# A change to a kernel

A Trainium2 kernel in raw Bass for eight cores. Each change is traced through the code before it is run; then its result is given, and at the end why.

## The inputs

From the reference program:

~~~python
kernel_name = 'mk_vit_tower_cls_d2_tok_img512_r4_559c61'
~~~

The reference program's inputs, by name, type and shape, before any split over the cores:

~~~text
x: float32 [8, 32, 32, 29]
cls_tok: float32 [1, 1, 128]
L0_tok_W: float32 [29, 128]
L0_attn_Wq: float32 [128, 512]
L0_attn_Wk: float32 [128, 512]
L0_attn_Wv: float32 [128, 1024]
L0_attn_Wo: float32 [1024, 128]
L0_attn_bo: float32 [128]
L0_attn_gamma: float32 [128]
L0_attn_beta: float32 [128]
L0_ffn_W_q: float32 [128, 1024]
L0_ffn_keys: float32 [8, 64, 2, 64]
L0_ffn_down_embed: float32 [16384, 128]
L0_ffn_up_embed: float32 [16384, 128]
L1_attn_kernel: float32 [3, 128, 128]
L1_ffn_r_w1: float32 [128, 32]
L1_ffn_r_b1: float32 [32]
L1_ffn_r_w2: float32 [32, 3]
L1_ffn_r_b2: float32 [3]
L1_ffn_wq0: float32 [128, 128]
L1_ffn_wk0: float32 [128, 128]
L1_ffn_wv0: float32 [128, 128]
L1_ffn_wo0: float32 [128, 128]
L1_ffn_wq1: float32 [128, 128]
L1_ffn_wk1: float32 [128, 64]
L1_ffn_wv1: float32 [128, 64]
L1_ffn_wo1: float32 [128, 128]
L1_ffn_wq2: float32 [128, 128]
L1_ffn_wk2: float32 [128, 16]
L1_ffn_wv2: float32 [128, 16]
L1_ffn_wo2: float32 [128, 128]
~~~

## The kernel

This version passes the check below. Parts that the changes do not touch are left out, as marked.

~~~python
import math
from contextlib import ExitStack
import numpy as np
import concourse.bass as bass
from concourse import mybir
FP32 = mybir.dt.float32
I32 = mybir.dt.int32
FR = mybir.dt.float32r
ALU = mybir.AluOpType
ACT = mybir.ActivationFunctionType
AX = mybir.AxisListType.X
CORES = 8
IMAGES = 2
SEQ = 1025
F = 29
D = 128
H0, K0 = 8, 64
NE_HEADS, NKEYS, DKEY, TOPK = 8, 64, 64, 16
H1, K1 = 8, 16
KV_OPTS = (8, 4, 1)
RH = D // 4
T = 114
NT = 9
SP = T * NT
CH = 342
NC = SP // CH
LAST = SEQ - (NT - 1) * T
BANK = 512
RUN = [TOPK // (i + 1) for i in range(TOPK)]
START = [sum(RUN[:i]) for i in range(TOPK)]
NCAND = sum(RUN)
SINGLES = next(i for i in range(TOPK) if RUN[i] == 1)
REMOVED = -3.0e38
UNITS = H0 * NT
CHUNKS = H0 * NC
STREAM = IMAGES * UNITS
ALL_CHUNKS = IMAGES * CHUNKS
RANK0 = 2048
LN_EPS = 1e-5
POST_EPS = 1e-6
MASKED = -1.0e9
TOKENS_SLOT = UNITS - NT
LOOK_SLOT = UNITS + 18
LAST_SLOTS = 12
STATS_SLOT = 11
RSTD_SLOT = STATS_SLOT + NT
NORM_SLOT = 50
SETUP_SLOTS = (37, 38, 40, 41, 46, 47)
HIDDEN_STEP = 3
PAIR_SLOTS = (1, 2, 4)
MOVES = 6
WHOLE_HEADS = range(H0, IMAGES * H0)
SIM_SLOTS = (0, 3, 5)
LOOK_PERIOD = 18
LOOK_STEPS = ((1, 1, 2, 4, 4, 5, 7, 8, 8, 9, 12, 17),
              (6, 6, 7, 10, 10, 11, 14, 16, 17, 18, 21, 25),
              (13, 13, 14, 15, 15, 16, 20, 21, 21, 23, 27, 29))
POOL_STEPS = ((5, 6, 10, 14), (11, 12, 19, 22), (16, 17, 25, 27))
EXP_SLOTS = (7, 13, 18)
def sim_slot(n):
    return LOOK_SLOT + NT * (n // 3) + SIM_SLOTS[n % 3]
def tile_start(t):
    return LOOK_SLOT + LOOK_PERIOD * (t // 3)
def look_steps(slot):
    return [(t, step) for step in range(12) for t in range(NT) if tile_start(t) + LOOK_STEPS[t % 3][step] == slot]
def pool_steps(slot):
    return [(t, step) for step in (3, 2, 0, 1) for t in range(NT) if tile_start(t) + POOL_STEPS[t % 3][step] == slot]
def look_exps(slot):
    return [t for t in range(NT) if tile_start(t) + EXP_SLOTS[t % 3] == slot]
def lookahead_jobs():
    jobs = [(-1, 0, "p", 0, c) for c in range(NC)] + [(-1, 0, "m", 0, c) for c in range(4)]
    for s in range(STREAM + LAST_SLOTS):
        head, r = s // NT, s % NT
        second = 1 if s < UNITS else 2
        if s >= 9 and (s - 9) % 3 == 0 and (s - 9) // 3 < ALL_CHUNKS:
            jobs.append((s, 0, "o", (s - 9) // 3 // NC, (s - 9) // 3))
        if head + 1 < IMAGES * H0:
            if r in PAIR_SLOTS:
                jobs.append((s, 0, "p", head + 1, PAIR_SLOTS.index(r)))
            if r in (6, 7, 8):
                jobs.append((s, second, "v", head + 1, r - 6))
        if s < NC:
            jobs.append((s, second, "v", 0, s))
        if s in SETUP_SLOTS:
            jobs.append((s, 2, "w", 0, SETUP_SLOTS.index(s)))
        if s == TOKENS_SLOT:
            jobs += [(s, second, "t", 0, c) for c in range(NC)]
        if 0 <= s - (LOOK_SLOT - 4) < NC:
            jobs.append((s, second, "x", 0, s - (LOOK_SLOT - 4)))
        if s == LOOK_SLOT - 1:
            jobs.append((s, second, "d", 0, 0))
        jobs += [(s, second, "s", 0, n) for n in range(2 * NT) if sim_slot(n) == s]
    return jobs
JOBS = lookahead_jobs()
FIRST_JOBS = sum(job[0] < 0 for job in JOBS)
def ring_items():
    def maxima(stage):
        p, c = stage // NC, stage % NC
        units = [(g * NT + t) * 2 + j for g in (2 * p, 2 * p + 1) for t in range(3 * c, 3 * c + 3) for j in range(2)]
        return [("max", n, part) for n in units for part in range(NC)]
    items = [(-1,) + item for item in maxima(0)]
    for stage in range(STAGES2):
        after = maxima(stage + 1) if stage + 1 < STAGES2 else []
        slot = NT * stage - 1
        items += [(slot,) + item for item in after[:AHEAD]]
        items += [(slot, "shift", g, stage % NC) for g in (2 * (stage // NC), 2 * (stage // NC) + 1)]
        later = after[AHEAD:]
        items += [(NT * stage + k * NT // len(later),) + item for k, item in enumerate(later)]
    items += [(min(NT * (n + 1) + 2, QUADS + 1), "sum", n, 0) for n in range(STAGES2)]
    items += [(min(NT * (n + 1) + 3, QUADS + 1), "norm", n, 0) for n in range(STAGES2)]
    items += [(min(NT * (NC + c + 1) + 4, QUADS + 1), "out", c, 0) for c in range(NC)]
    return sorted(items, key=lambda item: item[0])
AHEAD = 4
STAGES2 = 2 * NC
PASS1 = 4 * NT * 2
QUADS = 2 * NC * NT
RING = ring_items()
BUILDS = [(kind, g, c) for g in range(4) for kind in "qk" for c in range(NC)]
BUILD_BANKS = 5
def through_ring(*item):
    return 1 + next(r for r in range(len(RING)) if RING[r][1:] == item)
def items_at(slot):
    return [r for r, item in enumerate(RING) if item[0] == slot]
def jobs_at(slot, place):
    return [i for i, job in enumerate(JOBS) if job[:2] == (slot, place)]
def splits_before(i):
    return sum(is_split(job) for job in JOBS[:i])
def is_split(job):
    return job[2] == "p" or (job[2] == "v" and job[3] not in WHOLE_HEADS)
def projections_before(i):
    return sum(job[2] in "pv" for job in JOBS[:i])
def split_units(n):
    return sum(u // NT not in WHOLE_HEADS for u in range(n))
def splits_through(kind, head):
    return splits_before(last_job(kind, head)) + 1
def last_job(kind, head):
    return max(i for i, job in enumerate(JOBS) if job[2:4] == (kind, head))
def job_bank(i):
    return i if i < FIRST_JOBS else 7
def vit_kernel(nc, x, cls_tok, W, Wq, Wk, Wv, Wo, bo, gamma, beta, W_q, keys, down, up, qkv,
               r_w1, r_b1, r_w2, r_b2, wq, wk, wv, wo, pe, out):
    ctx = ExitStack()
    with ctx:
        def sb(name, shape, dt=FP32):
            return ctx.enter_context(nc.sbuf_tensor(name, shape, dt))
        def signal(name):
            return ctx.enter_context(nc.semaphore(name))
        ps = ctx.enter_context(nc.psum_tensor("ps", [128, 8 * BANK], FP32))
        def banks(first, n, p, w):
            return ps[0:p, first * BANK:(first + n) * BANK].rearrange("p (n w) -> p n w", n=n)[:, :, 0:w]
        ident = sb("ident", [128, 128])
        sum_row = sb("sum_row", [128, 128])
        marks = sb("marks", [128, 3, 2, K1])
        mark = sb("mark", [128, 3])
        q_sign = sb("q_sign", [128, 1])
        k_sign = sb("k_sign", [128, 1])
        ones1 = sb("ones1", [1, 128])
        rank_i = sb("rank_i", [T, NT], I32)
        rank = sb("rank", [T, NT])
        base_ = sb("base", [128, NT, D])
        base = base_[0:T, :, :]
        w_tok = sb("w_tok", [F, D])
        w_kq0 = sb("w_kq0", [D, H0, 2 * K0])
        w_vo = sb("w_vo", [D, H0, D])
        w_o0 = sb("w_o0", [D, H0, D])
        bo_t = sb("bo_t", [T, D])
        gamma_t = sb("gamma_t", [T, D])
        beta_t = sb("beta_t", [T, D])
        w_sim = sb("w_sim", [D, 2 * NE_HEADS * NKEYS])
        w_down = sb("w_down", [D, NCAND])
        w_up = sb("w_up", [NCAND, D])
        w_a1 = sb("w_a1", [D, 3, D])
        rw1 = sb("rw1", [D, RH])
        rb1 = sb("rb1", [RH, 1])
        rw2 = sb("rw2", [RH, 3])
        rb2 = sb("rb2", [1, 3])
        routes = sb("routes", [128, 3 * 3 * D + 3 * 2 * D])
        w_all = routes[:, 0:9 * D].rearrange("p (i n) -> p i n", i=3)
        wo_all = routes[:, 9 * D:15 * D].rearrange("p (i g n) -> p i g n", i=3, g=2)
        look_q = routes[:, 0:NE_HEADS * 2 * DKEY]
        look_keysT = routes[:, NE_HEADS * 2 * DKEY:NE_HEADS * (2 * DKEY + NKEYS)]
        prob_first = routes[0:T, 0:4 * NE_HEADS * NCAND].rearrange("p (r h c) -> p r h c", r=4, h=NE_HEADS)
        chosen = sb("chosen", [128, 3 * D + 2 * H1 * 4 * K1])
        w_sel = chosen[:, 0:3 * D]
        w_thrice = chosen[:, 3 * D:].rearrange("p (n h r c) -> p n h r c", n=2, h=H1, r=4)
        xnT_look = chosen[:, 0:SP]
        look_qT = chosen[:, 0:NE_HEADS * 2 * DKEY]
        wo_sel = sb("wo_sel", [128, 2, D])
        xin = sb("xin", [T, NT, F])
        h = sb("h", [T, NT, D])
        h_new = sb("h_new", [T, NT, D])
        xn = sb("xn", [T, NT, D])
        xnT = sb("xnT", [D, SP])
        y = sb("y", [T, NT, D])
        stats = sb("stats", [T, NT, 6])
        mv = sb("mv", [T, NT, 2])
        rst = sb("rst", [T, 4, NT])
        mv_h = sb("mv_h", [T, NT, 2])
        rst_h = sb("rst_h", [T, 1, NT])
        mv_y = sb("mv_y", [T, NT, 2])
        rst_y = sb("rst_y", [T, 1, NT])
        rings = sb("rings", [T, 6, SP])
        ring = rings[:, 0:3, :]
        mring = rings[:, 3:6, :]
        xinT = ring[0:F, 0, :]
        small = sb("small", [128, 64])
        token_sums = sb("token_sums", [128, 2, 3])
        rowmax = sb("rowmax", [T, UNITS])
        rowsum = sb("rowsum", [T, UNITS])
        rrec = sb("rrec", [T, UNITS])
        stage = sb("stage", [128, 2048])
        oT = sb("oT", [D, 2, CH])
        WIDE = 17424
        arena_words = WIDE + 2 * NT * CH + 4 + 560
        arena = nc.lookup_mloc(sb("arena", [128, arena_words])).addr
        def place(name, word, shape, dt=FP32):
            word = (word + 7) // 8 * 8
            words = (math.prod(shape[1:]) + 7) // 8 * 8
            assert word + words <= arena_words
            return nc.alloc_sbuf_tensor_at(name, shape, dt, offset=arena + 4 * word), word + words
        big, o = place("big", 0, [128, WIDE])
        q_high, o = place("q_high", 0, [128, 2, SP], FR)
        q_rest, o = place("q_rest", o, [128, 2, SP], FR)
        k_both, o = place("k_both", o, [128, 2, SP], FR)
        kq_rest, o = place("kq_rest", o, [128, SP], FR)
        kq_high = nc.alloc_sbuf_tensor_at("kq_high", [128, SP], FR, offset=nc.lookup_mloc(base_).addr)
        w_vT = chosen[:, 0:H0 * D].rearrange("p (h n) -> p h n", h=H0)
        at_v = o
        v_high, o = place("v_high", o, [T, 2, NT, D], FR)
        v_whole, _ = place("v_whole", at_v, [T, 2, NT, D])
        value_sb, _ = place("value_sb", o, [T, 2, 3, D])
        v_rest, o = place("v_rest", o, [T, 2, NT, D], FR)
        at_pt = o
        pt_high, o = place("pt_high", o, [T, 2, NT * CH], FR)
        pt_whole, _ = place("pt_whole", at_pt, [T, 2, NT * CH])
        pt_rest, o = place("pt_rest", o, [T, 2, NT * CH], FR)
        q1T = big[:, 0:SP]
        k1T = big[:, SP:2 * SP]
        w_qT = chosen[:, 0:D]
        v1 = big[0:T, 2 * SP:2 * SP + NT * D].rearrange("p (t n) -> p t n", t=NT)
        o = 2 * SP + NT * D
        pt1 = big[0:T, o:o + 2 * SP].rearrange("p (r k q) -> p r k q", r=2, k=NT)
        o = 0
        v2 = big[0:T, o:o + NT * 256].rearrange("p (t h c) -> p t h c", t=NT, h=H1)
        o += NT * 256
        o2T = big[:, o:o + 2 * SP].rearrange("p (g s) -> p g s", g=2)
        o += 2 * SP
        p2 = big[0:T, o:o + 8 * CH].rearrange("p (r j q) -> p r j q", r=4, j=2)
        o = max(o + 8 * CH, 2 * SP + NT * D + 4 * SP)
        q_even, o = place("q_even", o, [T, 4, SP], FR)
        q_odd = nc.alloc_sbuf_tensor_at("q_odd", [T, 4, SP], FR, offset=nc.lookup_mloc(rings).addr)
        q_head = (q_even, q_odd)
        head_rows = (slice(0, 64), slice(64, T))
        k4, o = place("k4", o, [128, 4, SP], FR)
        free_later = o
        qk_high, o = place("qk_high", o, [128, 2, SP], FR)
        mpad, o = place("mpad", o, [T, 4, NT, 128])
        prob_second, o = place("prob_second", free_later, [T, 4, NE_HEADS, NCAND])
        top = sb("top", [T, 2, 2, NE_HEADS, TOPK])
        sims = sb("sims", [T, 2, NE_HEADS * NKEYS])
        cand = stage[0:T, 0:2 * NE_HEADS * NCAND].rearrange("p (r h c) -> p r h c", r=2, h=NE_HEADS)
        left = stage[0:T, 2 * NE_HEADS * NCAND:4 * NE_HEADS * NCAND].rearrange("p (r h c) -> p r h c", r=2, h=NE_HEADS)
        best = sb("best", [T, 2, NE_HEADS, TOPK])
        look_sum = sb("look_sum", [T, 2, NE_HEADS])
# ... lines 265 to 268 left out
        def prob_of(n):
            return (prob_first if n < NT else prob_second)[:, n % 4, :, :]
# ... lines 271 to 286 left out
        STAGES = ("first", "lookup", "second", "argmin", "last")
# ... lines 288 to 376 left out
        NLOAD = [0]
        NLATE = [0]
        LOOKS = 2 * NT
# ... lines 380 to 385 left out
            def load_image(b):
                xb = xs[b, :, :]
                sp.dma_start(xin[1:T, 0, :], xb[0:T - 1, :]).then_inc(x_loaded, 16)
                sp.dma_start(xin[:, 1:NT - 1, :], xb[T - 1:T * (NT - 1) - 1, :]
                             .rearrange("(t p) f -> p t f", p=T)).then_inc(x_loaded, 16)
                sp.dma_start(xin[0:LAST, NT - 1, :], xb[T * (NT - 1) - 1:SEQ - 1, :]).then_inc(x_loaded, 16)
# ... lines 392 to 395 left out
            def load(dst, src):
                NLOAD[0] += 16
                sp.dma_start(dst, src).then_inc(loaded, 16)
# ... lines 399 to 402 left out
            def load_late(dst, src):
                NLATE[0] += 16
                sp.dma_start(dst, src).then_inc(late_loaded, 16)
# ... lines 406 to 422 left out
            def move_parts(head):
                low, high = slice(0, K0), slice(K0, 2 * K0)
                sp.wait_ge(rest_done, splits_before(last_job("p", head)) + 1)
                if head >= 2:
                    sp.wait_ge(score_ps, NT * (head - 1))
                for dst, rows, src, from_rows in ((k_both, low, kq_high, low), (k_both, high, kq_rest, low),
                                                  (q_high, low, kq_high, high), (q_high, high, kq_high, high),
                                                  (q_rest, low, kq_rest, high), (q_rest, high, kq_rest, high)):
                    sp.dma_start(dst[rows, head % 2, :].bitcast(FP32),
                                 src[from_rows, :].bitcast(FP32)).then_inc(moved, 16)
            for head in range(IMAGES * H0):
                move_parts(head)
            def load_routes():
                sp.wait_ge(routes_free, 1)
                for i, nkv in enumerate(KV_OPTS):
                    sp.dma_start(w_all[:, i, 0:D], wq[i]).then_inc(routes_loaded, 16)
                    for hh in range(H1):
                        kv = hh * nkv // H1
                        for first, w in ((D, wk), (2 * D, wv)):
                            sp.dma_start(w_all[:, i, first + K1 * hh:first + K1 * (hh + 1)],
                                         w[i][:, kv * K1:(kv + 1) * K1]).then_inc(routes_loaded, 16)
                        sp.dma_start(wo_all[32 * (hh % 4):32 * (hh % 4) + K1, i, hh // 4, :],
                                     wo[i][hh * K1:(hh + 1) * K1, :]).then_inc(routes_loaded, 16)
            def finish():
                for c in range(NC):
                    first, end = 3 * c, min(3 * c + 3, NT - 1)
                    sp.wait_ge(ring_read, through_ring("out", c, 0))
                    sp.dma_start(out[T * first:T * end, :].rearrange("(t p) d -> p t d", p=T),
                                 y[:, first:end, :]).then_inc(stored, 16)
                sp.dma_start(out[T * (NT - 1):SEQ, :], y[0:LAST, NT - 1, :]).then_inc(stored, 16)
# ... lines 453 to 455 left out
        ROUTE_LOADS = 16 * len(KV_OPTS) * (1 + 3 * H1)
        @block.gpsimd
        def _(pool):
# ... lines 459 to 478 left out
            def link(ins):
                done[0] += 1
                ins.then_inc(pool_seq, 1)
                pool.wait_ge(pool_seq, done[0])
# ... lines 483 to 501 left out
            def weigh(n):
                pool.wait_ge(marked, n + 1)
                pool.wait_ge(cexp_done, n + 1)
                marks_, w = left[:, n % 2, :, :], prob_of(n)
                link(nc.gpsimd.tensor_scalar(marks_, marks_, REMOVED, None, ALU.is_equal))
                nc.gpsimd.tensor_tensor(w, w, marks_, ALU.mult).then_inc(weighed, 1)
            def normalise_weights(n):
                pool.wait_ge(wsum_ready, n + 1)
                w = prob_of(n)
                over = look_over[:, n % 2, :].rearrange("p (g a) -> p g a", a=1)
                nc.gpsimd.tensor_tensor(w, w, over.broadcast_to([T, NE_HEADS, NCAND]),
                                        ALU.mult).then_inc(wnorm_ready, 1)
            def add_values(c):
                pool.wait_ge(values_copied, c - CHUNKS + 1)
                tiles = slice(3 * c % NT, 3 * c % NT + 3)
                nc.gpsimd.tensor_tensor(xn[:, tiles, :], xn[:, tiles, :], value_sb[:, c % 2, :, :],
                                        ALU.add).then_inc(values_added, 1)
            def stream():
                for s in range(STREAM + LAST_SLOTS + LOOK_PERIOD):
                    c = (s - 9) // 3
                    if (s - 9) % 3 == 0 and CHUNKS <= c < ALL_CHUNKS:
                        add_values(c)
                    for t, step in pool_steps(s):
                        if step < 2:
                            candidates(t, (step,))
                        elif step == 2:
                            weigh(t)
                        else:
                            normalise_weights(t)
# ... lines 531 to 559 left out
        def _(act):
            def copy(dst, src):
                return nc.scalar.activation(dst, src, ACT.Copy)
            def normed_T(k, dst, first):
                act.wait_ge(xnT_ps[k], 1)
                copy(dst[:].rearrange("p (c w) -> p c w", c=NC), banks(first, 3, D, CH)).then_inc(xnT_ready[k], 1)
            def summed_T(k, n):
                act.wait_ge(xnT_ps[k], 1)
                last_ = CH * (NC - 1)
                nc.scalar.activation(xnT[:, 0:last_].rearrange("p (c w) -> p c w", c=NC - 1), banks(0, NC - 1, D, CH),
                                     ACT.Copy, accum_out=token_sums[:, n, 0:1]).then_inc(xnT_ready[k], 1)
                nc.scalar.activation(xnT[:, last_:SEQ], ps[:, (NC - 1) * BANK:(NC - 1) * BANK + SEQ - last_],
                                     ACT.Copy, accum_out=token_sums[:, n, 1:2])
                copy(xnT[:, SEQ:SP], ps[:, (NC - 1) * BANK + SEQ - last_:(NC - 1) * BANK + CH]).then_inc(xnT_ready[k], 1)
            def patches(n):
                act.wait_ge(xT_ps, n)
                copy(xinT.rearrange("p (c w) -> p c w", c=NC), banks(0, 3, F, CH)).then_inc(xT_ready, 1)
            def sims_out(n):
                act.wait_ge(sim_ps, n + 1)
                if n >= 2:
                    act.wait_ge(top_ready, n - 1)
                copy(sims[:, n % 2, :], ps[0:T, 7 * BANK:8 * BANK]).then_inc(sim_sb, 1)
            def look_exp(n):
                act.wait_ge(logit_ready, n + 1)
                nc.scalar.activation(prob_of(n), prob_of(n), ACT.Exp).then_inc(cexp_done, 1)
            def look_hidden(n):
                act.wait_ge(hexp_ps, n)
                copy(hexp[:], ps[0:T, 7 * BANK:7 * BANK + NT * NCAND].rearrange(
                    "p (t c) -> p t c", t=NT)).then_inc(hidden_sb, 1)
            def weights_T(n):
                act.wait_ge(wexpT_ps, n)
                copy(wexpT.rearrange("p (c w) -> p c w", c=NC), banks(3, 3, NCAND, CH)).then_inc(wexpT_sb, 1)
            def stream():
                def values_out(c):
                    at = 3 * c % UNITS
                    act.wait_ge(over_sums_ready, c - CHUNKS + 1)
                    act.wait_ge(oproj_done, c + 1)
                    if c >= CHUNKS + 2:
                        act.wait_ge(values_added, c - CHUNKS - 1)
                    for j in range(3):
                        last = nc.scalar.activation(value_sb[:, c % 2, j, :], ps[0:T, 7 * BANK + j * D:7 * BANK + (j + 1) * D],
                                                    ACT.Copy, scale=rrec[:, at + j:at + j + 1])
                    last.then_inc(values_copied, 1)
# ... lines 603 to 639 left out
                for i in jobs_at(-1, 0):
                    high_part(i)
                for s in range(STREAM + LAST_SLOTS):
                    if s < STREAM:
                        act.wait_ge(score_ps, s + 1)
# ... lines 645 to 678 left out
            def second_projections():
                normed_T(2, xnT, 0)
                act.wait_ge(q1_ps, 1)
                nc.scalar.activation(q1T.rearrange("p (c w) -> p c w", c=NC), banks(0, 3, D, CH),
                                     ACT.Copy, scale=0.125).then_inc(q1_act, 1)
                act.wait_ge(q1_ps, 2)
                copy(k1T.rearrange("p (c w) -> p c w", c=NC), banks(3, 3, D, CH)).then_inc(k1_ready, 1)
                act.wait_ge(q1_ps, 3)
                copy(v1.rearrange("p (c j) d -> p c (j d)", c=NC), banks(0, 3, T, 3 * D)).then_inc(q1_act, 1)
            def look_and_attend():
                sims_out(LOOKS)
                sims_out(LOOKS + 1)
                for s in range(NT + 1):
                    u = s - 1
                    if 0 <= u:
                        act.wait_ge(p1T_ps, u + 1)
                        if u >= 2:
                            act.wait_ge(o1_ps, u - 1)
                        copy(pt1[:, u % 2, :, :].rearrange("p (i k) q -> p i (k q)", i=NC),
                             banks(3, 3, T, CH)).then_inc(p1T_sb, 1)
                    if s < NT:
                        act.wait_ge(s1_max, s + 1)
                        if s >= 2:
                            act.wait_ge(p1T_ps, s - 1)
                        nc.scalar.activation(rings[:, 4 + s % 2, 0:SEQ], ps[0:T, 0:SEQ], ACT.Exp,
                                             bias=rowmax[:, s:s + 1], scale=1.0,
                                             accum_out=rowsum[:, s:s + 1]).then_inc(p1_ready, 1)
                    if s + 1 < NT:
                        sims_out(LOOKS + 2 * s + 2)
                        sims_out(LOOKS + 2 * s + 3)
                    if s == HIDDEN_STEP:
                        look_hidden(2)
                    if 0 <= u:
                        look_exp(NT + u)
            def routed_setup():
                summed_T(4, 1)
                act.wait_ge(route_in, 1)
                nc.scalar.activation(small[0:1, 16:19], small[0:1, 13:16], ACT.Exp,
                                     accum_out=small[0:1, 19:20]).then_inc(route_exp, 1)
                for i, (kind, g, c) in enumerate(BUILDS):
                    act.wait_ge(build_ps, i + 1)
                    if i >= 2 * NC:
                        act.wait_ge(build_read, i - 2 * NC + 1)
                    dst = qk_high[:, "qk".index(kind), CH * c:CH * (c + 1)]
                    src = ps[:, i % BUILD_BANKS * BANK:i % BUILD_BANKS * BANK + CH]
                    if kind == "q":
                        copy(dst, src).then_inc(build_high, 1)
                    else:
                        nc.scalar.activation(dst, src, ACT.Identity, bias=mark[:, 2:3],
                                             scale=1.0).then_inc(build_high, 1)
            def result_chunk(gc):
                g, c = gc // NC, gc % NC
                act.wait_ge(pv3_quad, (gc + 1) * NT)
                copy(o2T[:, g, CH * c:CH * (c + 1)], ps[:, 4 * BANK:4 * BANK + CH]).then_inc(o3_sb, 1)
            def routed_attention():
                for m in range(QUADS + 1):
                    if m < QUADS:
                        kk = LAST if m % NT == NT - 1 else T
                        for n in (2 * m, 2 * m + 1):
                            act.wait_ge(s3_ps, n + 1)
                            if n >= 4:
                                act.wait_ge(pv3_quad, n // 2 - 1)
                            nc.scalar.activation(p2[0:kk, n % 4, :, :], banks(2 * (n % 2), 2, kk, CH),
                                                 ACT.Exp).then_inc(p3_ready, 1)
                    if m > 0 and m % NT == 0:
                        result_chunk(m // NT - 1)
            def load(dst, src):
                NLOAD[0] += 16
                act.dma_start(dst, src).then_inc(loaded, 16)
            load(w_vo[:], Wv.rearrange("m (h d) -> m h d", h=H0))
            load(bo_t[:], bass.AP(bo.tensor, 0, [[0, T], [1, D]]))
            load(w_o0[:], Wo.rearrange("(h d) n -> d h n", h=H0))
            patches(1)
            patches(2)
            normed_T(0, xnT, 3)
            stream()
            act.wait_ge(hidden_sb, 1)
            nc.scalar.activation(hexp[:], hexp[:], ACT.Gelu).then_inc(gelu_done, 1)
            weights_T(1)
            second_projections()
            normed_T(1, xnT_look, 0)
            look_and_attend()
            act.wait_ge(hidden_sb, 2)
            nc.scalar.activation(hexp[:], hexp[:], ACT.Gelu).then_inc(gelu_done, 1)
            weights_T(2)
            act.wait_ge(q1_ps, 4)
            copy(w_qT, ps[:, 7 * BANK:7 * BANK + D]).then_inc(q1_act, 1)
            summed_T(3, 0)
            nc.scalar.activation(small[0:1, 62:63], ones1[:, 0:1], ACT.Exp)
            routed_setup()
            routed_attention()
        @block.vector
        def _(dve):
            dve.wait_ge(pool_setup, 2)
            nc.vector.tensor_copy(rank[:], rank_i[:])
            nc.vector.reduce_max(mark[:], marks[:].rearrange("p n j c -> p n (j c)"),
                                 axis=AX).then_inc(dve_setup, 1)
            dve.wait_ge(dve_setup, 1)
            nc.vector.tensor_scalar(q_sign[:], mark[:, 0:1], -1.0, None, ALU.mult)
            nc.vector.tensor_tensor(k_sign[:], mark[:, 2:3], mark[:, 1:2], ALU.subtract).then_inc(dve_setup, 1)
            dve.wait_ge(dve_setup, 2)
            done = [0]
            def link(ins):
                done[0] += 1
                ins.then_inc(dve_seq, 1)
                dve.wait_ge(dve_seq, done[0])
            def stats_of(src):
                for t in range(NT):
                    last = nc.vector.bn_stats(stats[:, t, :], src[:, t, :])
                link(last)
            RSTD_STEPS = 12
            def rstd_step(step, eps):
                r, a, c, v = (rst[:, i, :] for i in range(4))
                if step == 0:
                    for t in range(NT):
                        last = nc.vector.bn_aggr(mv[:, t, :], stats[:, t, :])
                    link(last)
                elif step == 1:
                    link(nc.vector.tensor_scalar_add(v, mv[:, :, 1], eps))
                elif step == 2:
                    link(nc.vector.tensor_scalar(r.bitcast(I32), v.bitcast(I32), -0.5, 1597463007.0,
                                                 ALU.mult, ALU.add))
                elif step % 3 == 0:
                    link(nc.vector.tensor_tensor(a, r, r, ALU.mult))
                elif step % 3 == 1:
                    link(nc.vector.scalar_tensor_tensor(c, a, -0.5, v, ALU.mult, ALU.mult))
                else:
                    link(nc.vector.scalar_tensor_tensor(r, c, 1.5, r, ALU.add, ALU.mult))
            def rstd(eps):
                for step in range(RSTD_STEPS):
                    rstd_step(step, eps)
            def rstd_of(src, eps):
                stats_of(src)
                rstd(eps)
            def normalise(dst, src, first=0, end=NT):
                for t in range(first, end):
                    last = nc.vector.tensor_scalar(dst[:, t, :], src[:, t, :], mv[:, t, 0:1],
                                                   rst[:, 0, t:t + 1], ALU.subtract, ALU.mult)
                return last
            def over_tiles(v):
                return v[:].rearrange("p (a n) -> p a n", a=1).broadcast_to([T, NT, D])
            def wide(v):
                return v[:].rearrange("p (c j) d -> p c (j d)", c=NC)
            def row_max(first, dst):
                return nc.vector.tensor_reduce(dst, ps[0:T, first:first + SEQ], axis=AX, op=ALU.max, negate=True)
            def beside_stream(s):
                if 0 <= s - STATS_SLOT < NT:
                    t = s - STATS_SLOT
                    last = nc.vector.bn_stats(stats[:, t, :], h_new[:, t, :])
                    if t == NT - 1:
                        link(last)
                elif 0 <= s - RSTD_SLOT < RSTD_STEPS:
                    rstd_step(s - RSTD_SLOT, LN_EPS)
                elif 0 <= s - NORM_SLOT < NT:
                    t = s - NORM_SLOT
                    last = normalise(xn, h_new, t, t + 1)
                    if t == NT - 1:
                        last.then_inc(next_ready, 1)
                elif s == TOKENS_SLOT + 3:
                    dve.wait_ge(tokens_ps, NC)
                    nc.vector.tensor_tensor(xn[:], xn[:], over_tiles(bo_t), ALU.add)
                elif s == UNITS + 7:
                    dve.wait_ge(y_added, CHUNKS)
                    stats_of(y)
                    rstd(POST_EPS)
                elif s == UNITS + 8:
                    link(normalise(y, y))
                    dve.wait_ge(late_loaded, NLATE[0])
                    link(nc.vector.tensor_tensor(y[:], y[:], over_tiles(gamma_t), ALU.mult))
                elif s == UNITS + 9:
                    link(nc.vector.tensor_tensor(y[:], y[:], over_tiles(beta_t), ALU.add))
                    link(nc.vector.tensor_tensor(h[:], h[:], y[:], ALU.add))
                elif s == UNITS + 10:
                    stats_of(h)
                elif s == UNITS + 11:
                    rstd(LN_EPS)
                elif s == UNITS + 12:
                    normalise(y, h).then_inc(look_ready, 1)
            def stream():
                dve.wait_ge(loaded, NLOAD[0])
                nc.vector.tensor_tensor(y[:], xn[:], over_tiles(bo_t), ALU.add)
                def rest(i):
                    _, _, kind, head, c = JOBS[i]
                    dve.wait_ge(high_done, projections_before(i) + 1)
                    bank = ps[:, job_bank(i) * BANK:(job_bank(i) + 1) * BANK]
                    if kind == "v":
                        src = v_high[:, head % 2, 3 * c:3 * c + 3, :].rearrange("p t d -> p (t d)")
                        dst = v_rest[:, head % 2, 3 * c:3 * c + 3, :].rearrange("p t d -> p (t d)")
                        whole = bank[0:T, 0:3 * D]
                    else:
                        part = slice(CH * c, CH * (c + 1))
                        src, dst, whole = kq_high[:, part], kq_rest[:, part], bank[:, 0:CH]
                    nc.vector.tensor_tensor(dst, whole, src.bitcast(FP32), ALU.subtract).then_inc(rest_done, 1)
                for i in jobs_at(-1, 0):
                    if is_split(JOBS[i]):
                        rest(i)
                for s in range(STREAM + LAST_SLOTS):
                    for i in jobs_at(s, 0):
                        if is_split(JOBS[i]):
                            rest(i)
                    c = (s - 9) // 3
                    early = (s - 6) // 3
                    if (s - 6) % 3 == 0 and CHUNKS <= early < ALL_CHUNKS:
                        at = 3 * early % UNITS
                        dve.wait_ge(prob_ready, 3 * early + 3)
                        nc.vector.reciprocal(rrec[:, at:at + 3], rowsum[:, at:at + 3]).then_inc(over_sums_ready, 1)
                    if (s - 9) % 3 == 0 and 0 <= c < CHUNKS:
                        at = 3 * c % UNITS
                        link(nc.vector.reciprocal(rrec[:, at:at + 3], rowsum[:, at:at + 3]))
                        dve.wait_ge(oproj_done, c + 1)
                        for j in range(3):
                            t = (3 * c + j) % NT
                            last = nc.vector.scalar_tensor_tensor(
                                y[:, t, :], ps[0:T, 7 * BANK + j * D:7 * BANK + (j + 1) * D],
                                rrec[:, at + j:at + j + 1], y[:, t, :], ALU.mult, ALU.add)
                        last.then_inc(y_added, 1)
                    for t, step in look_steps(s):
                        look_step(t, step)
                    if s < STREAM:
                        dve.wait_ge(score_sb, s + 1)
                        if s >= 3:
                            dve.wait_ge(probT_ps, s - 2)
                        link(nc.vector.tensor_scalar(mring[:, s % 3, 0:SEQ], ring[:, s % 3, 0:SEQ], 0.0,
                                                     MASKED * math.sqrt(K0), ALU.is_equal, ALU.mult))
                        nc.vector.tensor_tensor_reduce(
                            out=mring[:, s % 3, 0:SEQ], in0=ring[:, s % 3, 0:SEQ], in1=mring[:, s % 3, 0:SEQ],
                            scale=-1.0 / math.sqrt(K0), scalar=3.0e38, op0=ALU.add, op1=ALU.min,
                            accum_out=rowmax[:, s % UNITS:s % UNITS + 1]).then_inc(masked, 1)
                    for i in jobs_at(s, 1):
                        if is_split(JOBS[i]):
                            rest(i)
                    u = s - 2
                    if 0 <= u < STREAM and u // NT not in WHOLE_HEADS:
                        c, j = u // 3, u % 3
                        dve.wait_ge(probT_high, u + 1)
                        part = (slice(0, T), slice(None), slice(None), slice(T * j, T * (j + 1)))
                        high = pt_high[:, c % 2, :].bitcast(FP32).rearrange("p (i k q) -> p i k q", i=NC, k=3)
                        dst = pt_rest[:, c % 2, :].rearrange("p (i k q) -> p i k q", i=NC, k=3)
                        nc.vector.tensor_tensor(dst[part],
                                                banks(3, 3, T, CH).rearrange("p i (k q) -> p i k q", k=3),
                                                high[part], ALU.subtract).then_inc(probT_sb, 1)
                    for i in jobs_at(s, 2):
                        if is_split(JOBS[i]):
                            rest(i)
                    beside_stream(s)
            def attended():
                link(nc.vector.tensor_tensor(xn[:], xn[:], over_tiles(gamma_t), ALU.mult))
                link(nc.vector.tensor_tensor(xn[:], xn[:], over_tiles(beta_t), ALU.add))
                link(nc.vector.tensor_tensor(h_new[:], h_new[:], xn[:], ALU.add))
                rstd_of(h_new, LN_EPS)
                normalise(xn, h_new).then_inc(xn_ready[1], 1)
            def best_of_side(n, half):
                src = sims[:, n % 2, :].rearrange("p (g k) -> p g k", k=NKEYS)
                tt = top[:, n // 2 % 2, n % 2, :, :]
                if half == 0:
                    dve.wait_ge(sim_sb, n + 1)
                    for g in range(NE_HEADS):
                        last = nc.vector.max(tt[:, g, 0:8], src[:, g, :])
                    link(last)
                elif half == 1:
                    for g in range(NE_HEADS):
                        last = nc.vector.match_replace(src[:, g, :], tt[:, g, 0:8], src[:, g, :], REMOVED)
                    link(last)
                else:
                    for g in range(NE_HEADS):
                        last = nc.vector.max(tt[:, g, 8:16], src[:, g, :])
                    last.then_inc(top_ready, 1)
            def best_of_tile(t):
                after = [0, 0]
                for half in range(3):
                    for side in range(2):
                        n = 2 * t + side
                        src = sims[:, side, :].rearrange("p (g k) -> p g k", k=NKEYS)
                        tt = top[:, t % 2, side, :, :]
                        if half == 0:
                            dve.wait_ge(sim_sb, n + 1)
                        else:
                            dve.wait_ge(dve_seq, after[side])
                        for g in range(NE_HEADS):
                            if half == 1:
                                last = nc.vector.match_replace(src[:, g, :], tt[:, g, 0:8], src[:, g, :], REMOVED)
                            else:
                                places = slice(4 * half, 4 * half + 8)
                                last = nc.vector.max(tt[:, g, places], src[:, g, :])
                        if half == 2:
                            last.then_inc(top_ready, 1)
                        else:
                            done[0] += 1
                            after[side] = done[0]
                            last.then_inc(dve_seq, 1)
            def mark_best(n, step):
                half = step // 2
                src = (cand if half == 0 else left)[:, n % 2, :, :]
                places = slice(8 * half, 8 * half + 8)
                if step == 0:
                    dve.wait_ge(cand_ready, n + 1)
                for g in range(NE_HEADS):
                    if step % 2 == 0:
                        last = nc.vector.max(best[:, n % 2, g, places], src[:, g, :])
                    else:
                        last = nc.vector.match_replace(left[:, n % 2, g, :], best[:, n % 2, g, places],
                                                       src[:, g, :], REMOVED)
                if step == 3:
                    last.then_inc(marked, 1)
                else:
                    link(last)
            def weight_sums(n):
                dve.wait_ge(weighed, n + 1)
                link(nc.vector.reduce_sum(look_sum[:, n % 2, :], prob_of(n), axis=AX))
                nc.vector.reciprocal(look_over[:, n % 2, :], look_sum[:, n % 2, :]).then_inc(wsum_ready, 1)
            def over_heads(n):
                dve.wait_ge(wnorm_ready, n + 1)
                nc.vector.reduce_sum(wexp[:, n % NT, :], prob_of(n).rearrange("p h c -> p c h"),
                                     axis=AX).then_inc(heads_added, 1)
            def look_step(n, step):
                if step < 6:
                    best_of_side(2 * n + step // 3, step % 3)
                elif step < 10:
                    mark_best(n, step - 6)
                elif step == 10:
                    weight_sums(n)
                else:
                    over_heads(n)
            def expert_weights(n):
                dve.wait_ge(gelu_done, n)
                dve.wait_ge(heads_added, n * NT)
                nc.vector.tensor_tensor(wexp[:], wexp[:], hexp[:], ALU.mult).then_inc(wexp_ready, 1)
            def look_and_attend():
                for s in range(NT + 4):
                    if s < NT:
                        best_of_tile(NT + s)
                        dve.wait_ge(s1_ps, s + 1)
                        row_max(0, rowmax[:, s:s + 1]).then_inc(s1_max, 1)
                    u = s - 2
                    if 0 <= u < NT:
                        link(nc.vector.reciprocal(rrec[:, u:u + 1], rowsum[:, u:u + 1]))
                        dve.wait_ge(o1_ps, u + 1)
                        nc.vector.tensor_scalar(y[:, u, :], ps[0:T, 6 * BANK:6 * BANK + D], rrec[:, u:u + 1], None,
                                                ALU.mult).then_inc(o1_read, 1)
                    if 0 <= s - 1 < NT:
                        for step in range(4):
                            mark_best(NT + s - 1, step)
                    if 0 <= u < NT:
                        weight_sums(NT + u)
                    if 0 <= s - 3 < NT:
                        over_heads(NT + s - 3)
            def both_cases():
                dve.wait_ge(p1T_ps, NT)
                whole = rings[:].rearrange("p r s -> p (r s)")[:, 4 * SP:4 * SP + NT * D].rearrange("p (t d) -> p t d", t=NT)
                link(nc.vector.tensor_tensor(whole, h[:], y[:], ALU.add))
                rstd_of(whole, LN_EPS)
                nc.vector.tensor_copy(mv_y[:], mv[:])
                link(nc.vector.tensor_copy(rst_y[:], rst[:, 0:1, :]))
            def select_case(keep):
                mean, rs = mv[:, :, 0], rst[:, 0, :]
                drop = small[0:T, 30:30 + NT]
                link(nc.vector.tensor_scalar(drop, keep, -1.0, 1.0, ALU.mult, ALU.add))
                nc.vector.tensor_tensor(mv_h[:, :, 0], mv_h[:, :, 0], drop, ALU.mult)
                nc.vector.tensor_tensor(rst_h[:, 0, :], rst_h[:, 0, :], drop, ALU.mult)
                nc.vector.tensor_tensor(mean, mv_y[:, :, 0], keep, ALU.mult)
                link(nc.vector.tensor_tensor(rs, rst_y[:, 0, :], keep, ALU.mult))
                nc.vector.tensor_tensor(mean, mean, mv_h[:, :, 0], ALU.add)
                link(nc.vector.tensor_tensor(rs, rs, rst_h[:, 0, :], ALU.add))
            def add_attended():
                dve.wait_ge(xnT_ready[3], 2)
                nc.vector.tensor_tensor(small[:, 8:9], token_sums[:, 0, 0:1], token_sums[:, 0, 1:2],
                                        ALU.add).then_inc(xsum_ready, 1)
                for n in range(2):
                    dve.wait_ge(ksum_ps, n + 1)
                    nc.vector.tensor_copy(small[:, 6 + n:7 + n], ps[:, 6 * BANK:6 * BANK + 1]).then_inc(ksum_ready, 1)
                keep = small[0:T, 40:40 + NT]
                dve.wait_ge(rs_ps, 1)
                rs, eq = small[0:T, 20:20 + NT], small[0:T, 30:30 + NT]
                link(nc.vector.memset(rs, -3.0e38))
                nc.vector.tensor_scalar(rs[:, 0:NT - 1], ps[0:T, 7 * BANK:7 * BANK + NT - 1], -1.0, None, ALU.mult)
                link(nc.vector.tensor_scalar(rs[0:LAST, NT - 1:NT], ps[0:LAST, 7 * BANK + NT - 1:7 * BANK + NT],
                                             -1.0, None, ALU.mult))
                nc.vector.reduce_max(small[0:T, 2:3], rs, axis=AX).then_inc(rs_part, 1)
                dve.wait_ge(rs_all, 1)
                link(nc.vector.scalar_tensor_tensor(eq, rs, small[0:T, 4:5], rank[:], ALU.is_equal, ALU.mult))
                nc.vector.reduce_max(small[0:T, 3:4], eq, axis=AX).then_inc(rs_part, 1)
                dve.wait_ge(rs_all, 2)
                link(nc.vector.tensor_scalar(keep, rank[:], small[0:T, 5:6], None, ALU.not_equal))
                select_case(keep)
                for t in range(NT):
                    last = nc.vector.scalar_tensor_tensor(h[:, t, :], y[:, t, :], keep[:, t:t + 1], h[:, t, :],
                                                          ALU.mult, ALU.add)
                link(last)
            def routed_setup():
                dve.wait_ge(xnT_ready[4], 2)
                nc.vector.tensor_scalar(small[:, 9:10], token_sums[:, 1, 0:1], token_sums[:, 1, 1:2], 1.0 / SEQ,
                                        ALU.add, ALU.mult).then_inc(mean_ready, 1)
                dve.wait_ge(r1_ps, 1)
                nc.vector.tensor_scalar(small[0:RH, 10:11], ps[0:RH, 6 * BANK:6 * BANK + 1], rb1[:], 0.0,
                                        ALU.add, ALU.max).then_inc(r1_ready, 1)
                dve.wait_ge(r2_ps, 1)
                lg, ex, oh = small[0:1, 13:16], small[0:1, 16:19], small[0:1, 50:53]
                link(nc.vector.tensor_tensor(lg, ps[0:1, 7 * BANK:7 * BANK + 3], rb2[:], ALU.add))
                link(nc.vector.reduce_max(small[0:1, 12:13], lg, axis=AX))
                nc.vector.tensor_scalar(lg, lg, small[0:1, 12:13], None, ALU.subtract).then_inc(route_in, 1)
                dve.wait_ge(route_exp, 1)
                link(nc.vector.reciprocal(small[0:1, 11:12], small[0:1, 19:20]))
                link(nc.vector.tensor_scalar(lg, ex, small[0:1, 11:12], None, ALU.mult))
                link(nc.vector.reduce_max(small[0:1, 12:13], lg, axis=AX))
                link(nc.vector.tensor_scalar(oh, lg, small[0:1, 12:13], None, ALU.is_equal))
                link(nc.vector.tensor_tensor(small[0:1, 54:55], oh[:, 0:1], oh[:, 1:2], ALU.mult))
                link(nc.vector.tensor_tensor(oh[:, 1:2], oh[:, 1:2], small[0:1, 54:55], ALU.subtract))
                link(nc.vector.tensor_tensor(small[0:1, 55:56], oh[:, 0:1], oh[:, 1:2], ALU.add))
                nc.vector.tensor_scalar(oh[:, 2:3], small[0:1, 55:56], -1.0, 1.0, ALU.mult,
                                        ALU.add).then_inc(onehot, 1)
                dve.wait_ge(onehot_ps, 1)
                link(nc.vector.tensor_copy(small[:, 57:60], ps[:, 6 * BANK:6 * BANK + 3]))
                def choose(dst, parts):
                    link(nc.vector.tensor_scalar(dst, parts[0], small[:, 57:58], None, ALU.mult))
                    for i in (1, 2):
                        link(nc.vector.scalar_tensor_tensor(dst, parts[i], small[:, 57 + i:58 + i], dst,
                                                            ALU.mult, ALU.add))
# ... lines 1096 to 1118 left out
            def routed_values():
                dve.wait_ge(pads_zero, 2)
                dve.wait_ge(v2_ps, NC)
                for c in range(NC):
                    last = nc.vector.tensor_copy(
                        v2[:, 3 * c:3 * c + 3, :, 0:K1],
                        ps[0:T, c * BANK:c * BANK + 3 * D].rearrange("p (t h c) -> p t h c", t=3, h=H1))
                last.then_inc(v2_ready, 1)
# ... lines 1127 to 1131 left out
                def of(v):
                    return v[:].rearrange("p (g n) -> p g n", g=4)[:, 2 * p:2 * p + 2, tiles]
# ... lines 1134 to 1172 left out
            def first_tokens(dst, n):
                dve.wait_ge(tok_ready, n)
                nc.vector.tensor_tensor(wide(dst), banks(0, 3, T, 3 * D), wide(base), ALU.add).then_inc(tok_read, 1)
                dve.wait_ge(tok_read, n)
# ... lines 1177 to 1208 left out
        def _(pe_):
            def mm(out_, lhsT, rhs, start=True, stop=True):
                return nc.tensor.matmul(out_, lhsT, rhs, start=start, stop=stop)
# ... lines 1212 to 1235 left out
            def three_chunks(first, lhsT, rhs):
                for c in range(NC):
                    last = mm(ps[0:lhsT.shape[1], (first + c) * BANK:(first + c) * BANK + CH], lhsT,
                              rhs[:, CH * c:CH * (c + 1)])
                return last
            def tokens_T(src, width, first=0):
                for t in range(NT):
                    at = (first + t // 3) * BANK + (t % 3) * T
                    last = nc.tensor.transpose(ps[0:width, at:at + T], src[:, t, :], ident[0:T, 0:T])
                return last
            def by_token(first, xT_, rhs):
                for t in range(NT):
                    at = (first + t // 3) * BANK + (t % 3) * D
                    last = mm(ps[0:T, at:at + D], xT_[:, T * t:T * (t + 1)], rhs)
                return last
            def normed_T(k, first):
                pe_.wait_ge(xn_ready[k], 1)
                tokens_T(y if k == 2 else xn, D, first).then_inc(xnT_ps[k], 1)
                pe_.wait_ge(xnT_ready[k], 1 if k < 3 else 2)
            def patches(n):
                pe_.wait_ge(x_loaded, 48)
                pe_.sem_clear(x_loaded)
                tokens_T(xin, F).then_inc(xT_ps, 1)
                pe_.wait_ge(xT_ready, n)
                pe_.wait_ge(tok_w_loaded, 16)
                by_token(0, xinT, w_tok[:]).then_inc(tok_ready, 1)
            def similarities(n):
                t, side = n // 2 % NT, n % 2
                mm(ps[0:T, 7 * BANK:8 * BANK], xnT_look[:, T * t:T * (t + 1)],
                   w_sim[:, side * BANK:(side + 1) * BANK]).then_inc(sim_ps, 1)
            def expert_output(n):
                pe_.wait_ge(wexp_ready, n)
                pe_.wait_ge(late_loaded, NLATE[0])
                tokens_T(wexp, NCAND, 3).then_inc(wexpT_ps, 1)
                pe_.wait_ge(wexpT_sb, n)
                by_token(3, wexpT, w_up[:]).then_inc(eout_ps, 1)
            def fuse_weights(i, c):
                if c == 2:
                    pe_.wait_ge(fuse_sb, 2)
                first = job_bank(i) * BANK
                for n in range(4):
                    hh = 4 * (c % 2) + n
                    dst = ps[:, first + n * D:first + (n + 1) * D]
                    if c < 2:
                        last = nc.tensor.transpose(dst, w_vo[:, hh, :], ident[:])
                    else:
                        last = mm(dst, w_vT[:, hh, :], w_o0[:, hh, :])
                last.then_inc(fuse_ps, 1)
            def stream():
                def wait_probT(u):
                    if u // NT in WHOLE_HEADS:
                        pe_.wait_ge(probT_high, u + 1)
                    else:
                        pe_.wait_ge(probT_sb, split_units(u + 1))
# ... lines 1290 to 1340 left out
                for i in jobs_at(-1, 0):
                    job(i)
                for s in range(STREAM + LAST_SLOTS):
                    if s < STREAM:
                        head, t = s // NT, s % NT
# ... lines 1346 to 1407 left out
            def look_hidden():
                for t in range(NT):
                    at = 7 * BANK + t * NCAND
                    last = mm(ps[0:T, at:at + NCAND], xnT_look[:, T * t:T * (t + 1)], w_down[:])
                last.then_inc(hexp_ps, 1)
            def more_similarities(n):
                pe_.wait_ge(sim_sb, n)
                similarities(n)
            def second_projections():
                three_chunks(0, w_a1[:, 0, :], xnT).then_inc(q1_ps, 1)
                three_chunks(3, w_a1[:, 1, :], xnT).then_inc(q1_ps, 1)
                pe_.wait_ge(q1_act, 1)
                by_token(0, xnT, w_a1[:, 2, :]).then_inc(q1_ps, 1)
                pe_.wait_ge(q1_act, 2)
# ... lines 1422 to 1496 left out
            def in_thirds(items, split):
                a, b = (len(items) // 3, 2 * len(items) // 3) if split else (0, 0)
                return items[:a], items[a:b], items[b:]
# ... lines 1500 to 1570 left out
_INS = ['x', 'cls_tok', 'L0_tok_W', 'L0_attn_Wq', 'L0_attn_Wk', 'L0_attn_Wv', 'L0_attn_Wo', 'L0_attn_bo',
# ... lines 1572 to 1575 left out
def position_table():
    position = np.arange(2 * (SEQ - 1), dtype=np.float32)[:, None]
    div_term = np.exp(np.arange(0, D, 2, dtype=np.float32) * (-math.log(10000.0) / D))
    pe = np.zeros((2 * (SEQ - 1), D), dtype=np.float32)
    pe[:, 0::2] = np.sin(position * div_term)
    pe[:, 1::2] = np.cos(position * div_term)
    table = np.zeros((SP, D), np.float32)
    table[1:SEQ] = pe[:SEQ - 1]
    return table
def kernel(**inputs):
# ... lines 1586 to 1589 left out
    for name in _INS + ['position_table']:
# ... lines 1591 to 1593 left out
        aps[name] = nc.dram_tensor(f"in_{name}", shape, mybir.dt.from_np(a.dtype), kind="ExternalInput").ap()
    out = nc.dram_tensor("out", (SEQ, D), FP32, kind="ExternalOutput").ap()
# ... lines 1596 to 1604 left out
~~~

## The check

Each version is built for the chip and then run in the instruction-level simulator with its race detector on. The run must end, and the outputs must be finite and agree with the reference within bounds. A version can fail by a data race, a semaphore race, a deadlock, NaN or inf, wrong values, a read of memory that it has not written, or a refusal by the build. The simulator fills memory that was never written with NaN and refuses most reads of bytes that still belong to an earlier tile.

## Change 1, to the kernel above

~~~diff
--- before.py
+++ after.py
@@ -41,7 +41,7 @@
 MASKED = -1.0e9
 TOKENS_SLOT = UNITS - NT
 LOOK_SLOT = UNITS + 18
-LAST_SLOTS = 12
+LAST_SLOTS = 14
 STATS_SLOT = 11
 RSTD_SLOT = STATS_SLOT + NT
 NORM_SLOT = 50
@@ -62,11 +62,11 @@
 def tile_start(t):
     return LOOK_SLOT + LOOK_PERIOD * (t // 3)
 def look_steps(slot):
-    return [(t, step) for step in range(12) for t in range(NT) if tile_start(t) + LOOK_STEPS[t % 3][step] == slot]
+    return [(t, step) for step in range(12) for t in range(NT) if tile_start(t) + LOOK_STEPS[t % 3][step] + 1 == slot]
 def pool_steps(slot):
-    return [(t, step) for step in (3, 2, 0, 1) for t in range(NT) if tile_start(t) + POOL_STEPS[t % 3][step] == slot]
+    return [(t, step) for step in (3, 2, 0, 1) for t in range(NT) if tile_start(t) + POOL_STEPS[t % 3][step] + 1 == slot]
 def look_exps(slot):
-    return [t for t in range(NT) if tile_start(t) + EXP_SLOTS[t % 3] == slot]
+    return [t for t in range(NT) if tile_start(t) + EXP_SLOTS[t % 3] + 1 == slot]
 def lookahead_jobs():
     jobs = [(-1, 0, "p", 0, c) for c in range(NC)] + [(-1, 0, "m", 0, c) for c in range(4)]
     for s in range(STREAM + LAST_SLOTS):
@@ -873,6 +873,8 @@
                     if is_split(JOBS[i]):
                         rest(i)
                 for s in range(STREAM + LAST_SLOTS):
+                    for t, step in look_steps(s):
+                        look_step(t, step)
                     for i in jobs_at(s, 0):
                         if is_split(JOBS[i]):
                             rest(i)
@@ -892,8 +894,6 @@
                                 y[:, t, :], ps[0:T, 7 * BANK + j * D:7 * BANK + (j + 1) * D],
                                 rrec[:, at + j:at + j + 1], y[:, t, :], ALU.mult, ALU.add)
                         last.then_inc(y_added, 1)
-                    for t, step in look_steps(s):
-                        look_step(t, step)
                     if s < STREAM:
                         dve.wait_ge(score_sb, s + 1)
                         if s >= 3:
~~~

### Trace

1. The diff, in order.
   - `LAST_SLOTS` 12 -> 14 lengthens every loop over `STREAM + LAST_SLOTS`, the job table's included.
   - `look_steps`, `pool_steps` and `look_exps` gain `+ 1`. They place Vector, Pool and Activation work on `sims`, `top`, `cand`, `left`, `best`, `prob_of`, `look_sum`, `look_over` and `wexp`.
   - Vector's `look_step` loop goes from just before the mask to the head of the slot, ahead of `rest` and `y_added`.
   No shape, operand or address changes.

2. Range. UNITS = 72, STREAM = 144, LOOK_SLOT = 90, `tile_start(8)` = 90 + 36 = 126. The last Vector step has offset 29, so slot 126 + 29 + 1 = 156. The loop was `range(156)`, ending at 155, and is now `range(158)`, ending at 157. All nine `heads_added` increments are emitted, so `dve.wait_ge(heads_added, n * NT)` can reach 9. The last `look_exps` slot is 126 + 18 + 1 = 145. The last pool slot is 126 + 28 = 154, inside 176.

3. Do slots 156 and 157 create extra jobs? In `lookahead_jobs`, "o" is guarded by `< ALL_CHUNKS` (last slot 9 + 3*47 = 150), p/v by `head + 1 < IMAGES * H0`, and the last `sim_slot(17)` = 90 + 45 + 5 = 140. JOBS is identical, and so are the counts derived from it. Vector's mask, probT and reciprocal blocks carry upper guards, and `add_values` has `c < ALL_CHUNKS`. Parts of the PE and Activation `stream` are left out, so their guards in the two new slots cannot be read.

4. Can the sims double buffer stall? `sims_out(n)` waits `top_ready >= n - 1`. Offsets within 18 slots: sims at 0, 3, 5, 9, 12, 14, then 18. The new tops finish at 3, 6, 8, 12, 15, 17. For n=2, the copy from slot 5 needs top 0 at 3. For n=3, 9 needs 6; for n=4, 12 needs 8; for n=5, 14 needs 12; for n=6, 18 needs 15. Each release precedes its consumer by two or more slots.

5. Could the moved Vector wait for `sim_sb` block PE or Activation? Formerly n=0 was awaited in the middle of offset 1; now it is at the head of offset 2. For n=3, offset 10 becomes the head of 11; for n=5, 15 becomes the head of 16. Vector has by then finished mask, `rest` and the other blocks of the previous slot, so more has been released before it waits.

6. Pool now has some look steps after an `add_values` that used to follow them. Tile 0: `candidates` at offsets 6 and 7, with `add_values` at offset 6 first. That waits `values_copied`, which needs `over_sums_ready` (Vector offset 3) and `oproj_done` (PE offset 6). Vector's `cand_ready` wait is at the head of 8, after all of Vector's slot 7. Tile 2: `candidates` at 17 and 18, `add_values` at 18 before the second, Vector's mark at 21. No printed edge points from offset 18 values to a later Vector slot.

7. Activation's exponent: offsets 8, 14, 19. Pool's second candidate step is at 7, 13, 18, and those need tops at the heads of 6, 12, 17. `logit_ready` is set in a left-out line; all three schedules move by the same slot, so their distances are unchanged. Weigh/normalise: tile 0 marked at 10, weigh 11, sums 13, normalise 15, heads 18. Tile 2: 24, 26, 28, 28, 30. In the last, Pool at 28 waits for Vector at the head of 28, and Vector waits for Pool only at 30, so no ring closes.

8. Are reused buffers still ordered? Vector's look steps keep their mutual order, as do Pool's. `left[:, 0]`: `weigh(0)` reads, `weight_sums(0)` waits `weighed`, and tile 2 marks later. `top[:, 0]`: tile 2's first max (14) follows tile 0's `cand_ready` wait (8). `cand`: `weigh(n)` waits `marked` before `candidates(n+2)`. These are explicit waits.

9. Same-engine reads after writes on Vector: the Trainium skill's VectorE page says its DRAIN does not make them safe without a semaphore. Max/match_replace pairs and the sum before its reciprocal still pass through `link`, whose counter follows the new emission order. The relocated neighbours (`rest`, mask, `y` accumulation) touch `kq_rest`, `mring`, `y` and `rrec`, none of which a look step reads. `beside_stream` ends at slot 84, before 91.

10. Bank 7: look steps touch only SBUF. `rest` for a p job at slot s now follows the look steps, so bank 7 is held longer. A later PE job would have to wait; its wait is left out, but `rest_done` counts keep the same order since JOBS did not change.

11. Weighing: no printed line yields a cycle, lost wait or missing step. The riskiest change is Vector's early `cand_ready` wait behind Pool's `add_values`; `pool.wait_ge(values_copied, c - CHUNKS + 1)` is met from earlier slots. The remaining doubt lies in unseen stream guards. The forecast is a pass.

Verdict before the run: it passes the check (chance of passing: 85 in 100).

### Result

The version passed the check. It also gave the right result on a Trainium2 chip.

## Why change 1 passed

A near version deadlocked:

~~~text
DeadlockException: Deadlock detected!
simulate(): machine quiescent with 35 timeline(s) still parked — deadlock:
  core 0 I-11463: parked on SemWait { wait: SyncWait { sync_type: semaphore, id: 164, ant_name: Some("wexp_ready"), wait_mode: sem_ge_imm, wait_value: Some(1), wait_reg: None }, receive_overhead_ns: 12 }
  core 0 I-240: parked on SemWait { wait: SyncWait { sync_type: semaphore, id: 200, ant_name: Some("routes_free"), wait_mode: sem_ge_imm, wait_value: Some(1), wait_reg: None }, receive_overhead_ns: 0 }
[cut]
~~~

From that version to this one:

~~~diff
--- before.py
+++ after.py
@@ -42,5 +42,5 @@
 TOKENS_SLOT = UNITS - NT
 LOOK_SLOT = UNITS + 18
-LAST_SLOTS = 12
+LAST_SLOTS = 14
 STATS_SLOT = 11
 RSTD_SLOT = STATS_SLOT + NT
~~~

The place where it could most easily have broken is the end of the Vector stream. For tile 8, `tile_start` gives 90 + 36 = 126 and its step 11 has offset 29, so with the added `+ 1` it falls in slot 156. `for s in range(STREAM + LAST_SLOTS)` with `LAST_SLOTS = 14` runs to slot 157 and emits it.

The near version differs only in `LAST_SLOTS = 12`, so its loop ended at 155 and `over_heads(8)` was never emitted. The stream part then gives 8 increments of `heads_added`, while `dve.wait_ge(heads_added, n * NT)` with n = 1 wants 9. Vector stops there, before `.then_inc(wexp_ready, 1)`. The message shows that effect: a wait on `wexp_ready` for 1, which is `pe_.wait_ge(wexp_ready, n)` in `expert_output(1)`. The wait on `routes_free` is likely a later effect; its increment is not printed. The message as printed is cut and does not show the `heads_added` wait.

The rule comes from the code: a step placed by equality with a slot exists only if the loop reaches that slot. The extra slots 156 and 157 add no job, since the latest job is "o" at 9 + 3*47 = 150. The Activation and Pool look steps end at 145 and 154, so they were inside their loops in both versions.

The trace in hindsight. Step 2 decided it: slot 156 against loops ending at 155 and 157, and the nine increments. Step 11 then ranks the `cand_ready` wait as riskiest and leaves the loop bound unnamed; the near run shows the bound was the fatal one.

Step 7 is false in "all three schedules move by the same slot, so their distances are unchanged". Vector goes from before the mask of slot s to the head of s + 1, less than a whole slot, so it waits on Pool slightly sooner. The pass shows this is harmless here.

Step 11 is also false where it says that the `values_copied` wait is met from earlier slots. `add_values(c)` and the "o" job of chunk c both fall in slot 9 + 3c, and `values_out(c)` waits for `oproj_done` of c + 1, so the wait depends on work of the same slot, as step 6 has it for offset 6. The counts of slots and increments hold on recount. Steps 3, 7 and 10 rest partly on left-out lines (the PE and Activation streams, `logit_ready`, the bank 7 wait); the pass settles those doubts for this version.

To carry over. When work placed by slot equality is shifted later, compute the last slot of each engine's schedule against its loop bound, and count the increments that the wait after the loop expects.
